# A change to a kernel

A Trainium2 kernel in raw Bass. Each change is traced through the code before it is run; then its result is given, and at the end why.

## The inputs

From the reference program:

~~~python
kernel_name = 'mk_xattn_ffn_d1_seqx_r8_e2d1ea'
~~~

The reference program's inputs, by name, type and shape:

~~~text
x: float32 [4, 256, 128]
ctx_768: float32 [4, 1601, 96]
L0_xattn_Wq: float32 [128, 512]
L0_xattn_Wk: float32 [96, 512]
L0_xattn_Wv: float32 [96, 512]
L0_xattn_Wo: float32 [512, 128]
L0_xattn_bo: float32 [128]
L0_ffn_router_w: float32 [128, 8]
L0_ffn_router_b: float32 [8]
L0_ffn_sw1: float32 [128, 256]
L0_ffn_sb1: float32 [256]
L0_ffn_sw2: float32 [256, 128]
L0_ffn_sb2: float32 [128]
L0_ffn_rw1: float32 [8, 128, 256]
L0_ffn_rb1: float32 [8, 256]
L0_ffn_rw2: float32 [8, 256, 128]
L0_ffn_rb2: float32 [8, 128]
~~~

## The kernel

This version passes the check below. Parts that the changes do not touch are left out, as marked.

~~~python
from contextlib import ExitStack
import concourse.bass as bass
from concourse import mybir
P = 128
WARM = 22
TOP = 2
RING = 3
LAG = 2
MOST = 2
LEAD = 1.8
SLOTS = 6
ALU = mybir.AluOpType
ACT = mybir.ActivationFunctionType
F32 = mybir.dt.float32
F32R = mybir.dt.float32r
AX = mybir.AxisListType
LN_EPS = 1e-5
def key_units(chunks):
    return [list(range(c, min(c + 2, chunks))) for c in range(0, chunks, 2)]
COST = {"max": 1.3, "v": 0.2, "g": 2.4, "shift": 1.2, "y": 1.0, "yt": 6.0, "xt": 1.5, "sums": 4.0,
        "router": 2.0, "wrow": 1.0, "v0": 0.0, "stats": 2.0, "normal": 1.0, "xn": 2.4, "rank": 3.0}
def plan(batches, pairs, chunks, heads_per_pair, tiles, blocks, halves, experts):
    units = key_units(chunks)
    n_units = len(units)
    order = [(b, p) for b in range(batches) for p in range(pairs)]
    tasks = [("g", 0, 0)]
    n_v0 = 0
    late = []
    for n, (b, p) in enumerate(order):
        maxima = [("max", b, p, i, t, k) for i in range(heads_per_pair) for t in range(tiles)
                  for k in range(blocks)]
        put = dict(late)
# ... lines 33 to 38 left out
        for m, task in enumerate(maxima):
# ... lines 40 to 44 left out
                tasks.append(put[m])
        late = [(2, ("shift", b, p))]
        if n == 0:
            rest = [("v0", c) for c in range(n_v0, chunks)]
            tasks += rest[:2] + [("shift", b, p)] + rest[2:]
            start = len(tasks)
            late = []
        if n + 1 == len(order):
            tasks.append(("shift", b, p))
    last_of = {t: n + 1 for n, t in enumerate(tasks)}
    flush = {4: {1: 8, 3: 4, 5: 4}, 6: {1: 8, 5: 8}}[SLOTS]
    sums_at = {4: 3, 6: 5}[SLOTS]
    behind = {(sums_at, 1): [("ring", ("sums",))], (6, 1): [("ring", ("y",))], (0, 2): [("ring", ("yt",))],
              (2, 2): [("norm",)], (3, 2): [("ring", ("xt",))], (4, 2): [("ring", ("router",)), ("exp",)],
              (5, 2): [("rank",)], (6, 2): [("best",)], (2, 3): [("ring", ("wrow",))]}
    main, held = [], []
    for n, (b, p) in enumerate(order):
        for u, unit in enumerate(units):
# ... lines 63 to 89 left out
                    elif qp == pairs - 1 and (qb + 1) % (batches // halves) == 0:
                        main.append(("ring", (name, half)) if x[0] == "ring" else (name, half))
    main += held + [("take", order[-1])]
    def cost(x):
        return COST[x[1][0]] if x[0] == "ring" else COST.get(x[0], 0.0)
    steps = sum(kind == "scores" for kind, _ in main)
    spread = steps * (batches * pairs - LEAD) / (batches * pairs)
    total = sum(COST[t[0]] for t in tasks[start:]) + sum(cost(x) for x in main)
    def event(task):
        return (task[0], task[1]) if task[0] in ("v0", "stats", "normal") else ("ring", task)
    out, done, step, spent, last = [event(t) for t in tasks[:start]], start, 0, 0.0, None
    for x in main:
        kind, w = x
        if kind == "scores":
            step += 1
        if kind == "scores" or kind == "values" and last != "values":
            need = last_of[("shift", w[0], w[1])] if kind == "scores" else 0
            put = 0
            while done < len(tasks) and (done < need or put < MOST and spent + COST[tasks[done][0]] / 2 < total * step / spread):
                out.append(event(tasks[done]))
                spent += COST[tasks[done][0]]
                done += 1
                put += 1
        out.append(x)
        spent += cost(x)
        last = kind
    return out
def plan_experts(experts, chunks, halves, last_pair):
    b = last_pair[0]
    last = halves - 1
    amid = {2: [("ring", ("y", b))], 4: [("ring", ("xt", b))], 5: [("ring", ("router", last))]}
    behind = {0: [("ring", ("sums",) + last_pair)], 2: [("ring", ("yt", b))], 3: [("norm", b)],
              5: [("exp", last)], 6: [("rank", last)], 7: [("best", last)]}
    out, n, waiting = [], 0, []
    for h in range(halves):
        for turn, e in enumerate([experts] + list(range(experts))):
            if e < experts:
                out.append(("ring", ("spread", h, e)))
            new = list(range(n, n + chunks))
            out += [("first", i) for i in new]
            out += [("weigh", i) for i in new if e < experts]
            if h == 0:
                out += amid.get(turn, [])
            if h == 1 and turn == 0:
                out.append(("ring", ("wrow", last)))
            out += [("split", i) for i in new]
            waiting.append(new)
            if len(waiting) > LAG:
                out += [("second", i) for i in waiting.pop(0)]
            if h and turn == LAG - 1:
                out.append(("out", h - 1))
            if h and turn == LAG:
                out.append(("back", h - 1))
            if h == 0:
                out += behind.get(turn, [])
            n += chunks
    return (out + [("second", i) for new in waiting for i in new]
            + [("out", halves - 1), ("back", halves - 1)])
def build(nc, x, ctxT, WqkT, Wv, Wo, bo, router_w, router_b, sw1, sb1, sw2, sb2, rw1, rb1, rw2, rb2, out):
    B, S, D = x.shape
    C, L = ctxT.shape[1:]
    INNER = Wv.shape[1]
    E, _, H = rw1.shape
    DH = 64
    HEADS = INNER // DH
    PAIRS = HEADS // 2
    T = S // P
    NT = B * T
    FULL = L // P
    REST = L - FULL * P
    CH = FULL + 1
    UNITS = key_units(CH)
    NU = len(UNITS)
    ROWC = C
    BLOCKS = 4
    BW = -(-L // BLOCKS)
    BW += BW % 2
    SCALE = float(DH) ** -0.5
    NE = E + 1
    HK = H // P
    HALF = 512
    NHALF = B * S // HALF
    TH = HALF // P
    WLO = 32
    assert D == P and 2 * DH == P and 0 < REST <= P and C + 1 <= P
    steps = plan(B, PAIRS, CH, 2, T, BLOCKS, NHALF, NE) + plan_experts(E, HK, NHALF, (B - 1, PAIRS - 1))
    ring_list = [w for kind, w in steps if kind == "ring"]
    ring_no = {w: k for k, w in enumerate(ring_list)}
    dve_no = {w: k for k, w in enumerate(w for w in ring_list if w[0] != "v")}
    act_no = {w: k for k, w in enumerate(w for w in ring_list if w[0] == "v")}
    def quarter(i):
        return slice(i * BW, min((i + 1) * BW, L))
    def unit_no(b, p, u):
        return (b * PAIRS + p) * NU + u
    with ExitStack() as ctx:
        def sb(name, shape, dt=F32):
            return ctx.enter_context(nc.sbuf_tensor(name, shape, dt))
        def sem(name):
            return ctx.enter_context(nc.semaphore(name))
        ident = sb("ident", [P, P])
        x_sb = sb("x_sb", [P, NT, D])
        x1 = x_sb
        xn = sb("xn", [P, NT, D])
        stats = sb("stats", [P, NT, 6])
# ... lines 194 to 200 left out
        ctx_raw = raw[0:C, 0:L]
# ... lines 202 to 207 left out
        g_hi, g_lo = g_hi_all[0:C + 1], g_lo_all[0:C]
        early = sb("early", [P, NT * P])
        wqk_sb = early[:, 0:PAIRS * (P + C)]
        wqT = early[:, 0:PAIRS * P].rearrange("p (c d) -> p c d", c=PAIRS)
        wkT = early[:, PAIRS * P:PAIRS * (P + C)].rearrange("p (c d) -> p c d", c=PAIRS)
        wv_hi = sb("wv_hi", [C, INNER], F32R)
        wv_lo = sb("wv_lo", [C, INNER], F32R)
        m_all = sb("m", [D, 2, HEADS, C], F32R)
        m_hi, m_lo = m_all[:, 0], m_all[:, 1]
# ... lines 217 to 220 left out
        wv_sb = probs[0:C, SLOTS - 1, 0, :]
# ... lines 222 to 233 left out
        w2_hi = sb("w2_hi", [P, NE, HK, D], F32R)
# ... lines 235 to 239 left out
        b2_rows = sb("b2_rows", [P, D])
# ... lines 241 to 251 left out
        wrow = early[:].rearrange("p (t r) -> p t r", t=NT)
        wT = sb("wT", [P, B * S], F32R)
        w_hi = sb("w_hi", [P, TH, E], F32R)
        outT = xn[:].rearrange("p (h t) d -> p h (t d)", h=NHALF)
        out_sb = x_sb
        HID = (B * PAIRS * NU - (6 if SLOTS == 6 else 4)) % SLOTS
        hid = probs[:, HID:HID + 2].rearrange("p a b c -> p (a b) c")
        HIDW = (HID + 2) % SLOTS
        hid_w = probs[:, HIDW:HIDW + 2].rearrange("p a b c -> p (a b) c")
        hid_hi, hid_lo = (t[:].rearrange("p a h s -> p (a h s)").rearrange("p (n c) -> p n c", c=HALF)
                          for t in (g_hi_all, g_lo_all))
        SPLITS = hid_hi.shape[1]
        def w2_lo(e):
            per = L // (HK * D)
            t = (ctxT_hi_all, ctxT_lo_all)[e // per]
            return t[:, B % 2, e % per * HK * D:(e % per + 1) * HK * D].rearrange("p (k d) -> p k d", k=HK)
        ps = ctx.enter_context(nc.psum_tensor("ps", [P, 8, 512], F32))
        def s_bank(n, c):
            return ps[:, 2 * (n % 2) + c, :]
        def ring(k):
            return ps[:, 4 + k % RING, :]
        o_bank = ps[:, 4 + RING, 0:S]
        HB = 3
        def out_bank(h):
            return ps[:, (7, 3)[h % 2], :]
        ctx_hi_ready, ctx_lo_ready = sem("ctx_hi_ready"), sem("ctx_lo_ready")
        wv_hi_ready, w2_hi_ready = sem("wv_hi_ready"), sem("w2_hi_ready")
        g_hi_ready, rden_ready, ranked = sem("g_hi_ready"), sem("rden_ready"), sem("ranked")
        wrow_zero = sem("wrow_zero")
        v_taken = sem("v_taken")
        s_wqk, s_x0, s_x, s_wv = sem("loaded_wqk"), sem("loaded_x0"), sem("loaded_x"), sem("loaded_wv")
        s_ctx = [sem(f"loaded_ctx{b}") for b in range(B)]
        s_wo, s_bias, s_w1, s_w2 = sem("loaded_wo"), sem("loaded_bias"), sem("loaded_w1"), sem("loaded_w2")
        s_rw, s_b2 = sem("loaded_router"), sem("loaded_b2")
# ... lines 286 to 291 left out
        setup_filled = sem("setup_filled")
        setup_taken = sem("setup_taken")
# ... lines 294 to 296 left out
        ring_taken = sem("ring_taken")
# ... lines 298 to 304 left out
        first_ready = sem("first_ready")
# ... lines 306 to 308 left out
        w2_split = sem("w2_split")
        w2_done = sem("w2_done")
        outT_taken = sem("outT_taken")
        back_filled, out_ready, s_out = sem("back_filled"), sem("out_ready"), sem("stored")
        def taken(w):
            return (v_taken, act_no[w] + 1) if w[0] == "v" else (ring_taken, dve_no[w] + 1)
        def activations(n):
            return (hid if items[n][1] == E else hid_w)[:, n % 4, :]
        def m_parts(i):
            hp = PAIRS // 2
            hi, lo = (m.rearrange("p (a two) c -> p two a c", two=2)[:, :, i * hp:(i + 1) * hp, :]
                      for m in (m_hi, m_lo))
            return hi, lo, ps[:, (2, 0)[i]:(4, 2)[i], 0:hp * C].rearrange("p two (a c) -> p two a c", a=hp)
        block = ctx.enter_context(nc.Block())
        items = [(h, e, k) for h in range(NHALF) for e in [E] + list(range(E)) for k in range(HK)]
        NI = len(items)
        LAST_LO = NI - HK
# ... lines 326 to 329 left out
        LAST_UNIT = B * PAIRS * NU
        LAST_PAIR = (B - 1, PAIRS - 1)
        HID_UNITS = LAST_UNIT - 4 if SLOTS == 6 else LAST_UNIT - 2
        HID_SUMS = (B * PAIRS - 1) * (NU - 1) + HID_UNITS - (LAST_UNIT - NU) - 1
        assert HID + 2 <= SLOTS and HIDW + 2 <= SLOTS and (HID_UNITS - 1) % SLOTS == HID + 1
        def add_probabilities(ops, engine, then_own, w):
            b, p, u, _ = w
            n, pair = unit_no(b, p, u), b * PAIRS + p
            acc = psum_keys[:, pair % 2]
            if u == 0:
                return
            engine.wait_ge(summed, pair * (NU - 1) + u - 1)
            engine.wait_ge(probs_ready, n + 1)
            pr = probs[:, n % SLOTS]
            if u == 1:
                if pair >= 2:
                    engine.wait_ge(ring_filled, ring_no[("sums",) + divmod(pair - 2, PAIRS)] + 1)
                ops.tensor_tensor(acc, probs[:, (n - 1) % SLOTS], pr, ALU.add).then_inc(summed, 1)
            elif u < NU - 1:
                ops.tensor_tensor(acc, acc, pr, ALU.add).then_inc(summed, 1)
            else:
                then_own(ops.tensor_tensor(acc[:, 0], acc[:, 0], acc[:, 1], ALU.add))
                ops.tensor_tensor(acc[0:REST, 0], acc[0:REST, 0], pr[0:REST, 0], ALU.add).then_inc(summed, 1)
        @block.sync
        def _(sp):
            xv = x_sb[:].rearrange("p (b j) d -> p b (j d)", j=T)
            xd = x.rearrange("b (p j) d -> p b (j d)", j=T)
            def load_ctx(b):
                if b:
                    sp.wait_ge(ctx_lo_ready, BLOCKS * b)
                sp.dma_start(ctx_raw, ctxT[b]).then_inc(s_ctx[b], 16)
            sp.dma_start(xv[:, 0:1], xd[:, 0:1]).then_inc(s_x0, 16)
            sp.dma_start(wqk_sb, WqkT).then_inc(s_wqk, 16)
            load_ctx(0)
            sp.dma_start(wv_sb, Wv).then_inc(s_wv, 16)
            sp.dma_start(xv[:, 1:B], xd[:, 1:B]).then_inc(s_x, 16)
            sp.dma_start(w1_sb[:, 0:E], rw1.rearrange("e d h -> d e h")).then_inc(s_w1, 16)
            sp.dma_start(w1_sb[:, E], sw1).then_inc(s_w1, 16)
            sp.dma_start(rw_sb[:], router_w).then_inc(s_rw, 16)
            sp.dma_start(rb_sb[:], router_b.rearrange("(o e) -> o e", o=1).to_broadcast([P, E])).then_inc(s_rw, 16)
            sp.dma_start(bias_rows[0:E * HK], rb1.rearrange("e (k p) -> (e k) p", p=P)).then_inc(s_bias, 16)
            sp.dma_start(bias_rows[E * HK:NE * HK], sb1.rearrange("(k p) -> k p", p=P)).then_inc(s_bias, 16)
            sp.dma_start(bias_rows[NE * HK:NE * HK + 1], bo.rearrange("(k p) -> k p", p=P)).then_inc(s_bias, 16)
            sp.dma_start(wo_sb[:], Wo.rearrange("(c p) d -> p c d", p=P)).then_inc(s_wo, 16)
            load_ctx(1)
            sp.wait_ge(pool_done, 4)
            sp.dma_start(b2_rows[0:E], rb2).then_inc(s_b2, 16)
            sp.dma_start(b2_rows[WLO:WLO + E], rb2).then_inc(s_b2, 16)
            sp.dma_start(b2_rows[E:E + 1], sb2.rearrange("(o d) -> o d", o=1)).then_inc(s_b2, 16)
            for b in range(2, B):
                load_ctx(b)
            sp.wait_ge(ctx_lo_ready, BLOCKS * B)
            sp.dma_start(w2_sb[:, 0:E], rw2.rearrange("e (k p) d -> p e k d", p=P)).then_inc(s_w2, 16)
            sp.dma_start(w2_sb[:, E], sw2.rearrange("(k p) d -> p k d", p=P)).then_inc(s_w2, 16)
            for h in range(NHALF):
                sp.wait_ge(out_ready, h + 1)
                bb = HALF // S
                sp.dma_start(out[h * bb:(h + 1) * bb].rearrange("b (p j) d -> p b (j d)", j=T),
                             out_sb[:, h * TH:(h + 1) * TH, :].rearrange("p (b j) d -> p b (j d)", j=T)
                             ).then_inc(s_out, 16)
            sp.wait_ge(s_out, 16 * NHALF)
        @block.gpsimd
        def _(pool):
            g = nc.gpsimd
            done = [0]
            def own(ins):
                done[0] += 1
                ins.then_inc(pool_done, 1)
            def then_own(ins):
                own(ins)
                pool.wait_ge(pool_done, done[0])
            def inverse_roots(tiles, round_no):
                pool.wait_ge(var_ready, round_no)
                g.tensor_tensor(rstd[:, tiles], veps[:, tiles], neg_half[:, tiles], ALU.pow).then_inc(rstd_ready, 1)
# ... lines 404 to 411 left out
            def low_part(b, i):
                pool.wait_ge(ctx_hi_ready, BLOCKS * b + i + 1)
                cs = quarter(i)
                g.tensor_tensor(ctxT_lo[:, b % 2, cs], ctx_raw[:, cs], ctxT_hi[0:C, b % 2, cs].bitcast(F32),
                                ALU.subtract).then_inc(ctx_lo_ready, 1)
# ... lines 417 to 433 left out
            then_own(g.tensor_copy(rw_hi[:], rw_sb[:]))
            g.tensor_tensor(w1_lo[:], w1_sb, w1_hi[:].bitcast(F32), ALU.subtract).then_inc(w_split, 1)
            g.tensor_tensor(rw_lo[:], rw_sb[:], rw_hi[:].bitcast(F32), ALU.subtract).then_inc(w_split, 1)
            pool.wait_ge(setup_filled, 2)
            g.memset(wrow, 0.0).then_inc(wrow_zero, 1)
            pool.wait_ge(wrow_zero, 1)
            g.memset(wrow[:, :, E:E + 1], 1.0).then_inc(wrow_zero, 1)
            pool.wait_ge(w_split, 3)
            pool.wait_ge(wrow_zero, 2)
            for kind, w in steps:
# ... lines 444 to 471 left out
        @block.scalar
        def _(act):
            def high_part(b, i):
                act.wait_ge(s_ctx[b], 16)
                if b >= 2:
                    act.wait_ge(scores_ready, unit_no(b - 1, 0, 0))
                cs = quarter(i)
                nc.scalar.copy(ctxT_hi[0:C, b % 2, cs], ctx_raw[:, cs]).then_inc(ctx_hi_ready, 1)
            for i in range(2):
                act.wait_ge(setup_filled, i + 1)
                hi, _, src = m_parts(i)
                nc.scalar.copy(hi, src).then_inc(first_ready, 1)
            act.wait_ge(setup_filled, 3)
            nc.scalar.copy(xnT_hi[:, 0:S], ps[:, 7, 0:S]).then_inc(first_ready, 1)
            for i in range(BLOCKS):
                high_part(0, i)
                if i == 0:
                    act.wait_ge(s_wv, 16)
                    nc.scalar.copy(wv_hi[:], wv_sb).then_inc(wv_hi_ready, 1)
            for kind, w in steps:
                if kind == "ctx":
                    high_part(*w)
                elif kind == "ring" and w[0] == "v":
                    b, c = w[1:]
# ... lines 496 to 550 left out
        def _(dve):
            v = nc.vector
            count = [0]
            def then_own(ins):
                count[0] += 1
                ins.then_inc(dve_done, 1)
                dve.wait_ge(dve_done, count[0])
            def halves(hi, lo, src, signal):
                then_own(v.tensor_copy(hi, src))
                v.tensor_tensor(lo, src, hi.bitcast(F32), ALU.subtract).then_inc(signal, 1)
            def moments(src, tiles):
                for t in tiles:
                    ins = v.bn_stats(stats[:, t, :], src[:, t, :])
                then_own(ins)
                for t in tiles:
                    ins = v.bn_aggr(mv[:, t, :], stats[:, t, :])
                then_own(ins)
                ts = slice(tiles[0], tiles[-1] + 1)
                v.tensor_scalar(veps[:, ts], mv[:, ts, 1], LN_EPS, None, ALU.add).then_inc(var_ready, 1)
            def normal(src, tiles, round_no):
                dve.wait_ge(rstd_ready, round_no)
                for t in tiles:
                    ins = v.tensor_scalar(xn[:, t, :], src[:, t, :], mv[:, t, 0:1], rstd[:, t:t + 1],
                                          ALU.subtract, ALU.mult)
                ins.then_inc(xn_ready, 1)
            dve.wait_ge(s_x0, 16)
            moments(x_sb, range(T))
            normal(x_sb, range(T), 1)
            dve.wait_ge(first_ready, 1)
            hi, lo, src = m_parts(0)
            v.tensor_tensor(lo, src, hi.bitcast(F32), ALU.subtract).then_inc(setup_taken, 1)
            dve.wait_ge(first_ready, 3)
            v.tensor_tensor(xnT_lo[:, 0:S], ps[:, 7, 0:S], xnT_hi[:, 0:S].bitcast(F32), ALU.subtract
                            ).then_inc(setup_taken, 1)
            hi, lo, src = m_parts(1)
            v.tensor_tensor(lo, src, hi.bitcast(F32), ALU.subtract).then_inc(setup_taken, 1)
            for kind, w in steps:
                if kind == "scores" and w[:2] == LAST_PAIR and w[3] == len(UNITS[w[2]]) - 1:
                    add_probabilities(v, dve, then_own, w)
                if kind == "ring" and w[0] != "v":
                    k = ring_no[w]
# ... lines 592 to 639 left out
                    elif w[0] == "router":
                        if b == 0:
                            dve.wait_ge(s_rw, 32)
                        v.tensor_tensor(logit[:], src[:, 0:TH * E].rearrange("p (t e) -> p t e", e=E),
                                        rb_sb[:].unsqueeze(1).to_broadcast([P, TH, E]), ALU.add).then_inc(ring_taken, 1)
                        dve.wait_ge(*taken(w))
                        v.tensor_reduce(neg_lmax[:], logit[:], AX.X, ALU.max, negate=True).then_inc(logit_ready, 1)
                    elif w[0] == "wrow":
                        v.tensor_copy(wT[:, b * HALF:(b + 1) * HALF], src).then_inc(ring_taken, 1)
                elif kind == "norm":
                    normal(x1, range(w * T, (w + 1) * T), B + w + 1)
# ... lines 651 to 681 left out
                    ins = v.tensor_tensor(hid_w[:, n % 4, :], ring(ring_no[("spread", h, e)]), hid[:, n % 4, :],
                                          ALU.mult)
# ... lines 684 to 703 left out
                                        hid_hi[:, n % SPLITS, :].bitcast(F32), ALU.subtract
                                        ).then_inc(hid_lo_ready, 1)
                elif kind == "out":
                    dve.wait_ge(w2_done, NI // NHALF * (w + 1))
                    v.tensor_copy(outT[:, w, :], out_bank(w)).then_inc(outT_taken, 1)
                elif kind == "back":
                    dve.wait_ge(back_filled, w + 1)
                    v.tensor_tensor(out_sb[:, w * TH:(w + 1) * TH, :],
                                    out_bank(w).rearrange("p (t d) -> p t d", t=TH),
                                    x1[:, w * TH:(w + 1) * TH, :], ALU.add).then_inc(out_ready, 1)
        @block.tensor
        def _(pe):
            mm, turn = nc.tensor.matmul, nc.tensor.transpose
            idr = ident[:]
            def three(dst, a_hi, a_lo, b_hi, b_lo, start=True, stop=True):
                mm(dst, a_hi, b_hi, start=start, stop=False)
                mm(dst, a_hi, b_lo, start=False, stop=False)
                return mm(dst, a_lo, b_hi, start=False, stop=stop)
            pe.wait_ge(pool_done, 1)
            for _ in range(WARM):
                mm(ps[0:DH, 4, 0:DH], ones[:], ones[:], start=True, stop=True)
            pe.wait_ge(s_wqk, 16)
            for h in range(HEADS):
                r = DH * (h % 2)
                i, j = divmod(h, HEADS // 2)
                ins = mm(ps[:, (2, 0)[i] + h % 2, (j // 2) * C:(j // 2 + 1) * C], wqT[r:r + DH, h // 2, :],
                         wkT[r:r + DH, h // 2, :], start=True, stop=True)
                if h % (HEADS // 2) == HEADS // 2 - 1:
                    ins.then_inc(setup_filled, 1)
            pe.wait_ge(consts_ready, 1)
            pe.wait_ge(xn_ready, 1)
            for t in range(T):
                ins = turn(ps[:, 7, t * P:(t + 1) * P], xn[:, t, :], idr)
            ins.then_inc(setup_filled, 1)
            def ring_free(k):
                if k >= RING:
                    pe.wait_ge(*taken(ring_list[k - RING]))
            for kind, w in steps:
                if kind == "ring":
# ... lines 743 to 755 left out
                            ins = turn(dst[:, (t1 - t0) * P:(t1 - t0) * P + nb], bias_rows[:, :], idr[0:nb, 0:nb])
                    elif w[0] == "g":
                        if b == 0:
                            pe.wait_ge(setup_taken, 2 if w[2] < PAIRS // 2 else 3)
                        if b and w[2] == 0:
                            pe.wait_ge(*taken(("xn", 1)))
                        for i in range(2):
                            h = 2 * w[2] + i
# ... lines 764 to 811 left out
                        pe.wait_ge(w_ready, b + 1)
                        for t in range(TH):
                            ins = turn(dst[:, t * P:(t + 1) * P], wrow[:, b * TH + t, :], idr)
                    elif w[0] == "spread":
                        h, e = w[1:]
                        pe.wait_ge(*taken(("wrow", h)))
                        ins = mm(dst, select[:, e:e + 1].to_broadcast([P, P]), wT[:, h * HALF:(h + 1) * HALF],
                                 start=True, stop=True)
                    ins.then_inc(ring_filled, 1)
                elif kind == "scores":
                    b, p, u, j = w
                    n, c = unit_no(b, p, u), UNITS[u][j]
                    if n == 0 and j == 0:
# ... lines 825 to 880 left out
                    three(ps[:, n % HB, :], w1_hi[:, e, ks], w1_lo[:, e, ks], xnT_hi[:, q], xnT_lo[:, q]
                          ).then_inc(h_ready, 1)
                elif kind == "second":
                    n, (h, e, k) = w, items[w]
                    per = NI // NHALF
                    acc = out_bank(h)
                    if n % per == 0:
                        pe.wait_ge(o_raw_ready, B * PAIRS)
                        pe.wait_ge(s_b2, 48)
                        pe.wait_ge(w2_split, NE)
                        pe.wait_ge(*taken(("wrow", h)))
                        mm(acc, b2_rows[:], wT[:, h * HALF:(h + 1) * HALF].bitcast(F32), start=True, stop=False)
                    pe.wait_ge(hid_lo_ready, n + 1)
                    three(acc, w2_hi[:, e, k, :], w2_lo(e)[:, k, :], hid_hi[:, n % SPLITS, :],
                          hid_lo[:, n % SPLITS, :], start=False, stop=(n % per == per - 1)).then_inc(w2_done, 1)
                elif kind == "back":
                    pe.wait_ge(outT_taken, w + 1)
                    for t in range(TH):
                        ins = turn(out_bank(w)[:, t * P:(t + 1) * P], outT[:, w, t * P:(t + 1) * P], idr)
                    ins.then_inc(back_filled, 1)
_INS = ["x", "ctx_T", "WqkT", "L0_xattn_Wv", "L0_xattn_Wo", "L0_xattn_bo",
        "L0_ffn_router_w", "L0_ffn_router_b", "L0_ffn_sw1", "L0_ffn_sb1", "L0_ffn_sw2", "L0_ffn_sb2",
        "L0_ffn_rw1", "L0_ffn_rb1", "L0_ffn_rw2", "L0_ffn_rb2"]
def kernel(**inputs):
# ... lines 905 to 910 left out
    given = dict(inputs)
    given["ctx_T"] = _np.transpose(inputs["ctx_768"], (0, 2, 1))
    wq, wk = _np.asarray(inputs["L0_xattn_Wq"]).T, _np.asarray(inputs["L0_xattn_Wk"]).T
    given["WqkT"] = _np.concatenate([w.reshape(-1, 128, w.shape[1]).transpose(1, 0, 2).reshape(128, -1)
                                     for w in (wq, wk)], axis=1)
    for name in _INS:
        a = _np.ascontiguousarray(given[name])
        arrays[f"in_{name}_dram"] = a
        args.append(nc.dram_tensor(f"in_{name}_dram", a.shape, _mybir.dt.from_np(a.dtype), kind="ExternalInput").ap())
    shape = inputs["x"].shape
    out = nc.dram_tensor("out_0_dram", shape, _mybir.dt.from_np(_np.dtype("float32")), kind="ExternalOutput").ap()
# ... lines 922 to 925 left out
~~~

## The check

Each version is built for the chip and then run in the instruction-level simulator with its race detector on. The run must end, and the outputs must be finite and agree with the reference within bounds. A version can fail by a data race, a semaphore race, a deadlock, NaN or inf, wrong values, a read of memory that it has not written, or a refusal by the build. The simulator fills memory that was never written with NaN and refuses most reads of bytes that still belong to an earlier tile. The race detector takes semaphore waits and drains, with what follows from them, as order. Queue order serves between TensorE's matmuls and transposes, except in the row-tile case below; on another engine it does not order a compute instruction's write after an earlier compute instruction's read, whatever the distance. It also counts as data races, when nothing orders them, two engines on one PSUM bank and 32-partition quadrant, reads included; two matmuls from different row tiles of one tiling mode into one bank and quadrant; and two Pool instructions in which different Q7 cores both read or both write the same 16 partitions, the cores being counted from each operand's start partition. A wait on an engine's compute instruction covers its earlier compute instructions. Most reads of SBUF or PSUM bytes last written under another tensor's name are refused, padding included.

## Change 1, to the kernel above

~~~diff
--- before.py
+++ after.py
@@ -6,8 +6,7 @@
 TOP = 2
 RING = 3
 LAG = 2
-MOST = 2
-LEAD = 1.8
+LEAD = 1.5
 SLOTS = 6
 ALU = mybir.AluOpType
 ACT = mybir.ActivationFunctionType
@@ -17,8 +16,11 @@
 LN_EPS = 1e-5
 def key_units(chunks):
     return [list(range(c, min(c + 2, chunks))) for c in range(0, chunks, 2)]
-COST = {"max": 1.3, "v": 0.2, "g": 2.4, "shift": 1.2, "y": 1.0, "yt": 6.0, "xt": 1.5, "sums": 4.0,
-        "router": 2.0, "wrow": 1.0, "v0": 0.0, "stats": 2.0, "normal": 1.0, "xn": 2.4, "rank": 3.0}
+PE_US = {"scores": 0.7, "v": 0.7, "values": 0.43, "max": 0.19, "g": 0.71, "shift": 0.44, "sums": 0.43, "y": 1.75,
+         "yt": 0.22, "xt": 0.22, "xn": 0.5, "router": 1.35, "wrow": 0.44}
+DVE_US = {"max": 0.51, "g": 1.45, "shift": 0.72, "sums": 2.3, "y": 0.5, "yt": 1.8, "norm": 1.6, "xt": 0.95,
+          "xn": 1.5, "router": 0.5, "rank": 2.6, "wrow": 0.7, "stats": 1.3, "normal": 1.6}
+EXP_US, COPY_US, TILING_US, HOP_US = 1.0, 0.6, 0.2, 0.08
 def plan(batches, pairs, chunks, heads_per_pair, tiles, blocks, halves, experts):
     units = key_units(chunks)
     n_units = len(units)
@@ -45,6 +47,7 @@
                 tasks.append(put[m])
         late = [(2, ("shift", b, p))]
         if n == 0:
+            tasks.insert(4, ("m", 1))
             rest = [("v0", c) for c in range(n_v0, chunks)]
             tasks += rest[:2] + [("shift", b, p)] + rest[2:]
             start = len(tasks)
@@ -54,9 +57,9 @@
     last_of = {t: n + 1 for n, t in enumerate(tasks)}
     flush = {4: {1: 8, 3: 4, 5: 4}, 6: {1: 8, 5: 8}}[SLOTS]
     sums_at = {4: 3, 6: 5}[SLOTS]
-    behind = {(sums_at, 1): [("ring", ("sums",))], (6, 1): [("ring", ("y",))], (0, 2): [("ring", ("yt",))],
-              (2, 2): [("norm",)], (3, 2): [("ring", ("xt",))], (4, 2): [("ring", ("router",)), ("exp",)],
-              (5, 2): [("rank",)], (6, 2): [("best",)], (2, 3): [("ring", ("wrow",))]}
+    behind = {(sums_at, 1): [("ring", ("sums",))], (0, 2): [("ring", ("y",))], (1, 2): [("ring", ("yt",))],
+              (2, 2): [("norm",)], (4, 2): [("ring", ("xt",))], (5, 2): [("ring", ("router",)), ("exp",)],
+              (6, 2): [("rank",), ("best",)], (3, 3): [("ring", ("wrow",))]}
     main, held = [], []
     for n, (b, p) in enumerate(order):
         for u, unit in enumerate(units):
@@ -90,36 +93,72 @@
                     elif qp == pairs - 1 and (qb + 1) % (batches // halves) == 0:
                         main.append(("ring", (name, half)) if x[0] == "ring" else (name, half))
     main += held + [("take", order[-1])]
-    def cost(x):
-        return COST[x[1][0]] if x[0] == "ring" else COST.get(x[0], 0.0)
-    steps = sum(kind == "scores" for kind, _ in main)
-    spread = steps * (batches * pairs - LEAD) / (batches * pairs)
-    total = sum(COST[t[0]] for t in tasks[start:]) + sum(cost(x) for x in main)
     def event(task):
-        return (task[0], task[1]) if task[0] in ("v0", "stats", "normal") else ("ring", task)
-    out, done, step, spent, last = [event(t) for t in tasks[:start]], start, 0, 0.0, None
+        return task if task[0] in ("v0", "stats", "normal", "m") else ("ring", task)
+    out, done = [event(t) for t in tasks[:start]], start
+    pe = dve = act = 0.0
+    free, exp_end, max_end, shift_end = [0.0] * RING, {}, {}, {}
+    n_exp = 0
+    index = {w: n for n, w in enumerate(order)}
+    def ready(task):
+        return max_end.get(task[1:3], 0.0) if task[0] == "shift" else 0.0
+    def put(x):
+        nonlocal pe, dve, act
+        out.append(x)
+        name, w = x[1][0] if x[0] == "ring" else x[0], x[1]
+        if x[0] == "ring":
+            pe = max(pe, free[-RING], ready(w)) + PE_US[name]
+            if name == "v":
+                act = max(act, pe + HOP_US) + COPY_US
+                free.append(act + HOP_US)
+                return
+        if name in DVE_US:
+            dve = max(dve, pe + HOP_US) + DVE_US[name] if x[0] == "ring" else dve + DVE_US[name]
+        if x[0] == "ring":
+            free.append(dve + HOP_US)
+        if name == "max":
+            max_end[w[1:3]] = dve + 0.3
+        if name == "shift":
+            shift_end[w[1:3]] = dve + HOP_US
+    last = None
     for x in main:
         kind, w = x
-        if kind == "scores":
-            step += 1
         if kind == "scores" or kind == "values" and last != "values":
             need = last_of[("shift", w[0], w[1])] if kind == "scores" else 0
-            put = 0
-            while done < len(tasks) and (done < need or put < MOST and spent + COST[tasks[done][0]] / 2 < total * step / spread):
-                out.append(event(tasks[done]))
-                spent += COST[tasks[done][0]]
+            n = index[w[0], w[1]] + (w[2] + 1) / n_units + LEAD
+            while done < len(tasks):
+                task = tasks[done]
+                pair = task[1] * pairs + task[2] if len(task) > 2 else 0
+                at = max(free[-RING], ready(task)) if event(task)[0] == "ring" else pe
+                if done >= need and (at > pe or pair > n):
+                    break
+                put(event(task))
                 done += 1
-                put += 1
-        out.append(x)
-        spent += cost(x)
+        if kind == "scores":
+            unit = w[:3]
+            if w[3] == 0:
+                pe = max(pe, shift_end.get((w[0], w[1]), 0.0), exp_end.get(n_exp - 2, 0.0))
+            pe += PE_US["scores"]
+            if w[3] == len(units[w[2]]) - 1:
+                act = max(act, pe + HOP_US) + EXP_US
+                exp_end[n_exp] = act + HOP_US
+                n_exp += 1
+            out.append(x)
+        elif kind == "values":
+            pe += PE_US["values"] + (TILING_US if last != "values" else 0.0)
+            out.append(x)
+        else:
+            put(x)
         last = kind
     return out
 def plan_experts(experts, chunks, halves, last_pair):
     b = last_pair[0]
     last = halves - 1
-    amid = {2: [("ring", ("y", b))], 4: [("ring", ("xt", b))], 5: [("ring", ("router", last))]}
+    per = (experts + 1) * chunks
+    parts = [(None,)] * last + [(0, 1)]
+    amid = {2: [("ring", ("y", b))], 5: [("ring", ("xt", b))], 6: [("ring", ("router", last))]}
     behind = {0: [("ring", ("sums",) + last_pair)], 2: [("ring", ("yt", b))], 3: [("norm", b)],
-              5: [("exp", last)], 6: [("rank", last)], 7: [("best", last)]}
+              6: [("exp", last)], 7: [("rank", last), ("best", last)]}
     out, n, waiting = [], 0, []
     for h in range(halves):
         for turn, e in enumerate([experts] + list(range(experts))):
@@ -130,21 +169,24 @@
             out += [("weigh", i) for i in new if e < experts]
             if h == 0:
                 out += amid.get(turn, [])
+            out += [("split", i) for i in new]
             if h == 1 and turn == 0:
                 out.append(("ring", ("wrow", last)))
-            out += [("split", i) for i in new]
             waiting.append(new)
             if len(waiting) > LAG:
-                out += [("second", i) for i in waiting.pop(0)]
+                out += [("second", (i, part)) for i in waiting.pop(0) for part in parts[i // per]]
             if h and turn == LAG - 1:
-                out.append(("out", h - 1))
+                out.append(("out", (h - 1, None)))
             if h and turn == LAG:
-                out.append(("back", h - 1))
+                out.append(("ring", ("back", h - 1, None)))
             if h == 0:
                 out += behind.get(turn, [])
             n += chunks
-    return (out + [("second", i) for new in waiting for i in new]
-            + [("out", halves - 1), ("back", halves - 1)])
+    rest = [i for new in waiting for i in new]
+    out += [("second", (i, 0)) for i in rest] + [("out", (last, 0))]
+    out += [("second", (i, 1)) for i in rest[:-chunks]] + [("ring", ("back", last, 0))]
+    out += [("second", (i, 1)) for i in rest[-chunks:]]
+    return out + [("out", (last, 1)), ("ring", ("back", last, 1))]
 def build(nc, x, ctxT, WqkT, Wv, Wo, bo, router_w, router_b, sw1, sb1, sw2, sb2, rw1, rb1, rw2, rb2, out):
     B, S, D = x.shape
     C, L = ctxT.shape[1:]
@@ -175,8 +217,9 @@
     steps = plan(B, PAIRS, CH, 2, T, BLOCKS, NHALF, NE) + plan_experts(E, HK, NHALF, (B - 1, PAIRS - 1))
     ring_list = [w for kind, w in steps if kind == "ring"]
     ring_no = {w: k for k, w in enumerate(ring_list)}
-    dve_no = {w: k for k, w in enumerate(w for w in ring_list if w[0] != "v")}
-    act_no = {w: k for k, w in enumerate(w for w in ring_list if w[0] == "v")}
+    sorts = [[w for w in ring_list if w[0] == name] for name in ("v", "back")]
+    sorts.append([w for w in ring_list if w[0] not in ("v", "back")])
+    nth = {w: k for some in sorts for k, w in enumerate(some)}
     def quarter(i):
         return slice(i * BW, min((i + 1) * BW, L))
     def unit_no(b, p, u):
@@ -208,8 +251,8 @@
         g_hi, g_lo = g_hi_all[0:C + 1], g_lo_all[0:C]
         early = sb("early", [P, NT * P])
         wqk_sb = early[:, 0:PAIRS * (P + C)]
-        wqT = early[:, 0:PAIRS * P].rearrange("p (c d) -> p c d", c=PAIRS)
-        wkT = early[:, PAIRS * P:PAIRS * (P + C)].rearrange("p (c d) -> p c d", c=PAIRS)
+        by_pair = wqk_sb.rearrange("p (c d) -> p c d", c=PAIRS)
+        wqT, wkT = by_pair[:, :, 0:P], by_pair[:, :, P:P + C]
         wv_hi = sb("wv_hi", [C, INNER], F32R)
         wv_lo = sb("wv_lo", [C, INNER], F32R)
         m_all = sb("m", [D, 2, HEADS, C], F32R)
@@ -252,7 +295,7 @@
         wrow = early[:].rearrange("p (t r) -> p t r", t=NT)
         wT = sb("wT", [P, B * S], F32R)
         w_hi = sb("w_hi", [P, TH, E], F32R)
-        outT = xn[:].rearrange("p (h t) d -> p h (t d)", h=NHALF)
+        outT = xn[:].rearrange("p t d -> p (t d)")
         out_sb = x_sb
         HID = (B * PAIRS * NU - (6 if SLOTS == 6 else 4)) % SLOTS
         hid = probs[:, HID:HID + 2].rearrange("p a b c -> p (a b) c")
@@ -272,8 +315,10 @@
             return ps[:, 4 + k % RING, :]
         o_bank = ps[:, 4 + RING, 0:S]
         HB = 3
-        def out_bank(h):
-            return ps[:, (7, 3)[h % 2], :]
+        def out_bank(h, part):
+            return ps[:, 3, :] if part is None else ps[:, (4 + RING, 3)[part], 0:S]
+        def tokens(h, part):
+            return slice(h * HALF, (h + 1) * HALF) if part is None else slice(h * HALF + part * S, h * HALF + part * S + S)
         ctx_hi_ready, ctx_lo_ready = sem("ctx_hi_ready"), sem("ctx_lo_ready")
         wv_hi_ready, w2_hi_ready = sem("wv_hi_ready"), sem("w2_hi_ready")
         g_hi_ready, rden_ready, ranked = sem("g_hi_ready"), sem("rden_ready"), sem("ranked")
@@ -309,16 +354,19 @@
         w2_split = sem("w2_split")
         w2_done = sem("w2_done")
         outT_taken = sem("outT_taken")
-        back_filled, out_ready, s_out = sem("back_filled"), sem("out_ready"), sem("stored")
+        acc_done, out_ready, s_out = sem("acc_done"), sem("out_ready"), sem("stored")
         def taken(w):
-            return (v_taken, act_no[w] + 1) if w[0] == "v" else (ring_taken, dve_no[w] + 1)
+            if w[0] == "v":
+                return v_taken, nth[w] + 1
+            if w[0] == "back":
+                return out_ready, nth[w] + 1
+            return ring_taken, nth[w] + 1
         def activations(n):
             return (hid if items[n][1] == E else hid_w)[:, n % 4, :]
         def m_parts(i):
-            hp = PAIRS // 2
-            hi, lo = (m.rearrange("p (a two) c -> p two a c", two=2)[:, :, i * hp:(i + 1) * hp, :]
-                      for m in (m_hi, m_lo))
-            return hi, lo, ps[:, (2, 0)[i]:(4, 2)[i], 0:hp * C].rearrange("p two (a c) -> p two a c", a=hp)
+            bank, n = ((0, 1), (2, PAIRS - 1))[i]
+            hi, lo = (m.rearrange("p (a two) c -> p two a c", two=2)[:, :, i:i + n, :] for m in (m_hi, m_lo))
+            return hi, lo, ps[:, bank:bank + 2, 0:n * C].rearrange("p two (a c) -> p two a c", a=n)
         block = ctx.enter_context(nc.Block())
         items = [(h, e, k) for h in range(NHALF) for e in [E] + list(range(E)) for k in range(HK)]
         NI = len(items)
@@ -357,11 +405,14 @@
             def load_ctx(b):
                 if b:
                     sp.wait_ge(ctx_lo_ready, BLOCKS * b)
-                sp.dma_start(ctx_raw, ctxT[b]).then_inc(s_ctx[b], 16)
+                for i in range(1 if b else BLOCKS):
+                    cs = slice(0, L) if b else quarter(i)
+                    sp.dma_start(ctx_raw[:, cs], ctxT[b][:, cs]).then_inc(s_ctx[b], 16)
             sp.dma_start(xv[:, 0:1], xd[:, 0:1]).then_inc(s_x0, 16)
-            sp.dma_start(wqk_sb, WqkT).then_inc(s_wqk, 16)
+            sp.dma_start(early[:, 0:P + C], WqkT[:, 0:P + C]).then_inc(s_wqk, 16)
             load_ctx(0)
             sp.dma_start(wv_sb, Wv).then_inc(s_wv, 16)
+            sp.dma_start(early[:, P + C:PAIRS * (P + C)], WqkT[:, P + C:PAIRS * (P + C)]).then_inc(s_wqk, 16)
             sp.dma_start(xv[:, 1:B], xd[:, 1:B]).then_inc(s_x, 16)
             sp.dma_start(w1_sb[:, 0:E], rw1.rearrange("e d h -> d e h")).then_inc(s_w1, 16)
             sp.dma_start(w1_sb[:, E], sw1).then_inc(s_w1, 16)
@@ -381,13 +432,17 @@
             sp.wait_ge(ctx_lo_ready, BLOCKS * B)
             sp.dma_start(w2_sb[:, 0:E], rw2.rearrange("e (k p) d -> p e k d", p=P)).then_inc(s_w2, 16)
             sp.dma_start(w2_sb[:, E], sw2.rearrange("(k p) d -> p k d", p=P)).then_inc(s_w2, 16)
-            for h in range(NHALF):
-                sp.wait_ge(out_ready, h + 1)
-                bb = HALF // S
-                sp.dma_start(out[h * bb:(h + 1) * bb].rearrange("b (p j) d -> p b (j d)", j=T),
-                             out_sb[:, h * TH:(h + 1) * TH, :].rearrange("p (b j) d -> p b (j d)", j=T)
-                             ).then_inc(s_out, 16)
-            sp.wait_ge(s_out, 16 * NHALF)
+            n = 0
+            for kind, w in steps:
+                if kind == "ring" and w[0] == "back":
+                    n += 1
+                    sp.wait_ge(out_ready, n)
+                    t = tokens(*w[1:])
+                    b0, b1 = t.start // S, t.stop // S
+                    sp.dma_start(out[b0:b1].rearrange("b (p j) d -> p b (j d)", j=T),
+                                 out_sb[:, b0 * T:b1 * T, :].rearrange("p (b j) d -> p b (j d)", j=T)
+                                 ).then_inc(s_out, 16)
+            sp.wait_ge(s_out, 16 * n)
         @block.gpsimd
         def _(pool):
             g = nc.gpsimd
@@ -434,7 +489,7 @@
             then_own(g.tensor_copy(rw_hi[:], rw_sb[:]))
             g.tensor_tensor(w1_lo[:], w1_sb, w1_hi[:].bitcast(F32), ALU.subtract).then_inc(w_split, 1)
             g.tensor_tensor(rw_lo[:], rw_sb[:], rw_hi[:].bitcast(F32), ALU.subtract).then_inc(w_split, 1)
-            pool.wait_ge(setup_filled, 2)
+            pool.wait_ge(setup_filled, 3)
             g.memset(wrow, 0.0).then_inc(wrow_zero, 1)
             pool.wait_ge(wrow_zero, 1)
             g.memset(wrow[:, :, E:E + 1], 1.0).then_inc(wrow_zero, 1)
@@ -472,24 +527,26 @@
         @block.scalar
         def _(act):
             def high_part(b, i):
-                act.wait_ge(s_ctx[b], 16)
+                act.wait_ge(s_ctx[b], 16 if b else 16 * (i + 1))
                 if b >= 2:
                     act.wait_ge(scores_ready, unit_no(b - 1, 0, 0))
                 cs = quarter(i)
                 nc.scalar.copy(ctxT_hi[0:C, b % 2, cs], ctx_raw[:, cs]).then_inc(ctx_hi_ready, 1)
-            for i in range(2):
-                act.wait_ge(setup_filled, i + 1)
-                hi, _, src = m_parts(i)
-                nc.scalar.copy(hi, src).then_inc(first_ready, 1)
-            act.wait_ge(setup_filled, 3)
+            act.wait_ge(setup_filled, 1)
+            hi, _, src = m_parts(0)
+            nc.scalar.copy(hi, src).then_inc(first_ready, 1)
+            act.wait_ge(setup_filled, 2)
             nc.scalar.copy(xnT_hi[:, 0:S], ps[:, 7, 0:S]).then_inc(first_ready, 1)
             for i in range(BLOCKS):
                 high_part(0, i)
-                if i == 0:
-                    act.wait_ge(s_wv, 16)
-                    nc.scalar.copy(wv_hi[:], wv_sb).then_inc(wv_hi_ready, 1)
+            act.wait_ge(s_wv, 16)
+            nc.scalar.copy(wv_hi[:], wv_sb).then_inc(wv_hi_ready, 1)
             for kind, w in steps:
-                if kind == "ctx":
+                if kind == "m":
+                    act.wait_ge(setup_filled, 3)
+                    hi, _, src = m_parts(1)
+                    nc.scalar.copy(hi, src).then_inc(first_ready, 1)
+                elif kind == "ctx":
                     high_part(*w)
                 elif kind == "ring" and w[0] == "v":
                     b, c = w[1:]
@@ -579,12 +636,14 @@
             dve.wait_ge(first_ready, 1)
             hi, lo, src = m_parts(0)
             v.tensor_tensor(lo, src, hi.bitcast(F32), ALU.subtract).then_inc(setup_taken, 1)
-            dve.wait_ge(first_ready, 3)
+            dve.wait_ge(first_ready, 2)
             v.tensor_tensor(xnT_lo[:, 0:S], ps[:, 7, 0:S], xnT_hi[:, 0:S].bitcast(F32), ALU.subtract
                             ).then_inc(setup_taken, 1)
-            hi, lo, src = m_parts(1)
-            v.tensor_tensor(lo, src, hi.bitcast(F32), ALU.subtract).then_inc(setup_taken, 1)
             for kind, w in steps:
+                if kind == "m":
+                    dve.wait_ge(first_ready, 3)
+                    hi, lo, src = m_parts(1)
+                    v.tensor_tensor(lo, src, hi.bitcast(F32), ALU.subtract).then_inc(setup_taken, 1)
                 if kind == "scores" and w[:2] == LAST_PAIR and w[3] == len(UNITS[w[2]]) - 1:
                     add_probabilities(v, dve, then_own, w)
                 if kind == "ring" and w[0] != "v":
@@ -644,6 +703,11 @@
                                         rb_sb[:].unsqueeze(1).to_broadcast([P, TH, E]), ALU.add).then_inc(ring_taken, 1)
                         dve.wait_ge(*taken(w))
                         v.tensor_reduce(neg_lmax[:], logit[:], AX.X, ALU.max, negate=True).then_inc(logit_ready, 1)
+                    elif w[0] == "back":
+                        t = tokens(*w[1:])
+                        t0, t1 = t.start // P, t.stop // P
+                        v.tensor_tensor(out_sb[:, t0:t1, :], src[:, 0:(t1 - t0) * P].rearrange("p (t d) -> p t d", d=D),
+                                        x1[:, t0:t1, :], ALU.add).then_inc(out_ready, 1)
                     elif w[0] == "wrow":
                         v.tensor_copy(wT[:, b * HALF:(b + 1) * HALF], src).then_inc(ring_taken, 1)
                 elif kind == "norm":
@@ -704,13 +768,12 @@
                                         hid_hi[:, n % SPLITS, :].bitcast(F32), ALU.subtract
                                         ).then_inc(hid_lo_ready, 1)
                 elif kind == "out":
-                    dve.wait_ge(w2_done, NI // NHALF * (w + 1))
-                    v.tensor_copy(outT[:, w, :], out_bank(w)).then_inc(outT_taken, 1)
-                elif kind == "back":
-                    dve.wait_ge(back_filled, w + 1)
-                    v.tensor_tensor(out_sb[:, w * TH:(w + 1) * TH, :],
-                                    out_bank(w).rearrange("p (t d) -> p t d", t=TH),
-                                    x1[:, w * TH:(w + 1) * TH, :], ALU.add).then_inc(out_ready, 1)
+                    h, part = w
+                    if part == 0:
+                        dve.wait_ge(acc_done, 1)
+                    else:
+                        dve.wait_ge(w2_done, NI // NHALF * (h + 1))
+                    v.tensor_copy(outT[:, tokens(h, part)], out_bank(h, part)).then_inc(outT_taken, 1)
         @block.tensor
         def _(pe):
             mm, turn = nc.tensor.matmul, nc.tensor.transpose
@@ -722,14 +785,15 @@
             pe.wait_ge(pool_done, 1)
             for _ in range(WARM):
                 mm(ps[0:DH, 4, 0:DH], ones[:], ones[:], start=True, stop=True)
+            def product_of_weights(i):
+                for p in ((0,), range(1, PAIRS))[i]:
+                    for r in range(2):
+                        rows, j = slice(DH * r, DH * r + DH), p - i
+                        ins = mm(ps[:, 2 * i + r, j * C:(j + 1) * C], wqT[rows, p, :], wkT[rows, p, :],
+                                 start=True, stop=True)
+                ins.then_inc(setup_filled, 1)
             pe.wait_ge(s_wqk, 16)
-            for h in range(HEADS):
-                r = DH * (h % 2)
-                i, j = divmod(h, HEADS // 2)
-                ins = mm(ps[:, (2, 0)[i] + h % 2, (j // 2) * C:(j // 2 + 1) * C], wqT[r:r + DH, h // 2, :],
-                         wkT[r:r + DH, h // 2, :], start=True, stop=True)
-                if h % (HEADS // 2) == HEADS // 2 - 1:
-                    ins.then_inc(setup_filled, 1)
+            product_of_weights(0)
             pe.wait_ge(consts_ready, 1)
             pe.wait_ge(xn_ready, 1)
             for t in range(T):
@@ -756,7 +820,7 @@
                             ins = turn(dst[:, (t1 - t0) * P:(t1 - t0) * P + nb], bias_rows[:, :], idr[0:nb, 0:nb])
                     elif w[0] == "g":
                         if b == 0:
-                            pe.wait_ge(setup_taken, 2 if w[2] < PAIRS // 2 else 3)
+                            pe.wait_ge(setup_taken, 3 if w[2] else 2)
                         if b and w[2] == 0:
                             pe.wait_ge(*taken(("xn", 1)))
                         for i in range(2):
@@ -812,12 +876,21 @@
                         pe.wait_ge(w_ready, b + 1)
                         for t in range(TH):
                             ins = turn(dst[:, t * P:(t + 1) * P], wrow[:, b * TH + t, :], idr)
+                    elif w[0] == "back":
+                        h, part = w[1:]
+                        pe.wait_ge(outT_taken, h + 1 + (part or 0))
+                        q = tokens(h, part)
+                        for t in range(q.start // P, q.stop // P):
+                            ins = turn(dst[:, t * P - q.start:(t + 1) * P - q.start], outT[:, t * P:(t + 1) * P], idr)
                     elif w[0] == "spread":
                         h, e = w[1:]
                         pe.wait_ge(*taken(("wrow", h)))
                         ins = mm(dst, select[:, e:e + 1].to_broadcast([P, P]), wT[:, h * HALF:(h + 1) * HALF],
                                  start=True, stop=True)
                     ins.then_inc(ring_filled, 1)
+                elif kind == "m":
+                    pe.wait_ge(s_wqk, 32)
+                    product_of_weights(1)
                 elif kind == "scores":
                     b, p, u, j = w
                     n, c = unit_no(b, p, u), UNITS[u][j]
@@ -881,23 +954,26 @@
                     three(ps[:, n % HB, :], w1_hi[:, e, ks], w1_lo[:, e, ks], xnT_hi[:, q], xnT_lo[:, q]
                           ).then_inc(h_ready, 1)
                 elif kind == "second":
-                    n, (h, e, k) = w, items[w]
+                    n, part = w
+                    h, e, k = items[n]
                     per = NI // NHALF
-                    acc = out_bank(h)
+                    acc, q = out_bank(h, part), tokens(h, part)
                     if n % per == 0:
                         pe.wait_ge(o_raw_ready, B * PAIRS)
                         pe.wait_ge(s_b2, 48)
                         pe.wait_ge(w2_split, NE)
+                        if h:
+                            pe.wait_ge(outT_taken, h)
                         pe.wait_ge(*taken(("wrow", h)))
-                        mm(acc, b2_rows[:], wT[:, h * HALF:(h + 1) * HALF].bitcast(F32), start=True, stop=False)
+                        mm(acc, b2_rows[:], wT[:, q].bitcast(F32), start=True, stop=False)
                     pe.wait_ge(hid_lo_ready, n + 1)
-                    three(acc, w2_hi[:, e, k, :], w2_lo(e)[:, k, :], hid_hi[:, n % SPLITS, :],
-                          hid_lo[:, n % SPLITS, :], start=False, stop=(n % per == per - 1)).then_inc(w2_done, 1)
-                elif kind == "back":
-                    pe.wait_ge(outT_taken, w + 1)
-                    for t in range(TH):
-                        ins = turn(out_bank(w)[:, t * P:(t + 1) * P], outT[:, w, t * P:(t + 1) * P], idr)
-                    ins.then_inc(back_filled, 1)
+                    cols = slice(q.start - h * HALF, q.stop - h * HALF)
+                    ins = three(acc, w2_hi[:, e, k, :], w2_lo(e)[:, k, :], hid_hi[:, n % SPLITS, cols],
+                                hid_lo[:, n % SPLITS, cols], start=False, stop=(n % per == per - 1))
+                    if part != 0:
+                        ins.then_inc(w2_done, 1)
+                    elif n == NI - 1:
+                        ins.then_inc(acc_done, 1)
 _INS = ["x", "ctx_T", "WqkT", "L0_xattn_Wv", "L0_xattn_Wo", "L0_xattn_bo",
         "L0_ffn_router_w", "L0_ffn_router_b", "L0_ffn_sw1", "L0_ffn_sb1", "L0_ffn_sw2", "L0_ffn_sb2",
         "L0_ffn_rw1", "L0_ffn_rb1", "L0_ffn_rw2", "L0_ffn_rb2"]
~~~

### Trace

1. Diff, in order.
 - Constants: `LEAD`, the timing tables, a new `put` scheduler, and a `("m", 1)` task at index 4.
 - `behind`: y, yt, xt, router and rank are moved.
 - `plan_experts`: "second" carries a part, "back" becomes a ring task, and the last half splits into parts 0 and 1.
 - `nth` replaces `dve_no`/`act_no`.
 - `by_pair` re-views `wqk_sb`.
 - `outT` is flat; `out_bank` uses bank 3 or banks 7 and 3.
 - `acc_done` replaces `back_filled`; `taken` gains "back".
 - `m_parts` uses banks 0-1, then 2 upward.
 - sync: `load_ctx(0)` becomes four DMAs on `s_ctx[0]`; WqkT becomes two DMAs on `s_wqk`; stores follow `steps`.
 - Pool waits `setup_filled` 3; ACT and DVE get an "m" step; PE gets `product_of_weights` and the "back" ring.

2. WARM and the first products. `mm(ps[0:DH, 4, ...])` is bank 4. `product_of_weights(0)` writes banks 0 and 1, columns 0 to C, for r=0 and r=1. The two row tiles (partitions 0-63, 64-127) go to different banks `2*i + r`, so they do not share one. For i=1, p=1..PAIRS-1 gives j=p-1, columns from 0, banks 2 and 3. `m_parts(1)` reads `ps[:, 2:4, 0:n*C]` with n=PAIRS-1, which matches. No row-tile conflict here.

3. `setup_filled`. PE order is product 0 (1), transposes of xn (2), "m" (3). ACT waits 1, then 2, then 3 in its "m" step; DVE waits `first_ready` 1, 2, 3. ACT produces `first_ready` 1 (m part 0), 2 (xnT_hi), 3 (m part 1). `setup_taken` runs 1, 2, 3, and in batch 0 "g" waits 2 for pair 0 and 3 otherwise. Is "m" ahead of the first "g" of pair 1? It is inserted at index 4, and `last_of` is built after the insertion; the exact place of g 1 is in left-out lines. Pool's memset of `wrow`, which aliases `early`, waits `setup_filled` 3, which follows the last reader of `wqT`. Closed by that wait.

4. Ring counts. `sorts` holds "v", "back" and the rest, so `nth` counts each class alone. "back" increments `out_ready` once each: with NHALF=2 the entries are (0,None), (1,0), (1,1), counts 1, 2, 3. The sync loop waits 1, 2, 3 and ends on `16*n`. `ring_free(k)` for a task three after a "back" waits `out_ready`. Consistent.

5. Output halves. Half 0 accumulates in bank 3, part None. `outT_taken` goes 1 for half 0, 2 for (1,0), 3 for (1,1); "back" waits `h + 1 + (part or 0)`: 1, 2, 3. Half 1's parts wait `outT_taken` 1 at the first item before the bias matmul into bank 7 or bank 3. Is bank 3 free of the early scores? `s_bank` covers banks 0-3, and the first "second" waits `o_raw_ready` B*PAIRS, which comes after the scores on the same PE queue; the ACT readers of the last scores come before the last probabilities, which the values product needs. `HB = 3` keeps hidden banks at 0-2. Closed by that wait.

6. Part 0 completion. Only `n == NI - 1` with part 0 increments `acc_done`, and DVE waits 1. Part 1 increments `w2_done`, NI//2 per half, so the last wait NI is reachable. Splits read by part 0 are read again by part 1 later, and `w2_done` is counted at the later reader. The hidden ring spare, `SPLITS`, is guarded in left-out lines.

7. The `by_pair` view. Host: `_np.concatenate([... for w in (wq, wk)], axis=1)` yields PAIRS blocks of q, each P wide, followed by PAIRS blocks of k, each C wide. This line is not in the diff. New view: pair p occupies columns `p*(P+C)` to `(p+1)*(P+C)`, q first. Question: does pair 0 get its key weights? `wkT[:, 0]` is columns 128 to 128+C, which on the host is q of pair 1. Pair 1's `wqT` starts at column P+C, inside the q blocks. With PAIRS above 1 the products mix wrong blocks. The values come out finite and wrong. This stands as a fault, seen only when outputs are compared.

8. The shared DMA semaphores. `load_ctx(0)` now runs, with no wait between, `sp.dma_start(ctx_raw[:, cs], ctxT[b][:, cs]).then_inc(s_ctx[b], 16)` for i=0..3. ACT waits `16 * (i + 1)`. At i=0 the wait is 16 while up to four DMAs are in flight, total 64. Which increments meet 16? The Trainium skill (DMA page) states that each of up to 16 engines posts its own +1, that completion is not FIFO per issuing engine, and that two DMAs in flight on one semaphore can let a wait pass before the first has landed. Eight engines of quarter 0 and eight of quarter 1 also make 16. Nothing else gates the copy of quarter 0: `setup_filled` 2 concerns wqk and x0.

9. The same test on `s_wqk`. DMA one, `early[:, 0:P + C]`, adds 16; DMA two is issued later on the same queue with no wait and adds 16. PE waits 16 before product 0 and 32 before product 1. The first wait can be met by a mixture. In the earlier code each partial stage had its own semaphore (`s_x0` against `s_x`, `s_ctx` per b), and the printed waits on shared ones (`s_rw` 32, `s_b2` 48) are for full totals. No line closes this.

10. Remaining places. The quarter DMAs cover `quarter(i)` to L together, so all of `ctx_raw` is written. `wv_hi` moves after four high parts with its own wait. `wT[:, q]` is sliced by tokens in both forms.

11. Weighing. Two faults stand: partial waits on semaphores that several in-flight DMAs raise (steps 8 and 9), and the key and query blocks misread (step 7). The first is met at the first `s_ctx`/`s_wqk` wait, while the run is checked; the second shows only in the compared output. A semaphore race is forecast first, with wrong values behind it if the detector accepts one queue's DMAs as ordered.

Verdict before the run: it fails with a semaphore race (chance of passing: 4 in 100).

### Result

The version failed with a semaphore race.

~~~text
SemaphoreRace: PE (I-2672) waits for semaphore $109 loaded_wqk >= 16, which can be met by SP (I-53) (incremented it to 16) and also by SP (I-59) (incremented it to 32): on hardware the wait may pass after either.
~~~

## Trying a fix

Step 9: PE's wait on loaded_wqk >= 16 is met by SP I-53 or I-59, both in flight. Step 8's s_ctx[0] waits share the slip, and step 7's host layout must interleave pairs. Each early DMA needs its own semaphore.

~~~diff
--- before.py
+++ after.py
@@ -327,4 +327,6 @@
         s_wqk, s_x0, s_x, s_wv = sem("loaded_wqk"), sem("loaded_x0"), sem("loaded_x"), sem("loaded_wv")
         s_ctx = [sem(f"loaded_ctx{b}") for b in range(B)]
+        s_quarter = [s_ctx[0]] + [sem(f"loaded_quarter{i}") for i in range(1, BLOCKS)]
+        s_wqk_rest = sem("loaded_wqk_rest")
         s_wo, s_bias, s_w1, s_w2 = sem("loaded_wo"), sem("loaded_bias"), sem("loaded_w1"), sem("loaded_w2")
         s_rw, s_b2 = sem("loaded_router"), sem("loaded_b2")
@@ -408,10 +410,10 @@
                 for i in range(1 if b else BLOCKS):
                     cs = slice(0, L) if b else quarter(i)
-                    sp.dma_start(ctx_raw[:, cs], ctxT[b][:, cs]).then_inc(s_ctx[b], 16)
+                    sp.dma_start(ctx_raw[:, cs], ctxT[b][:, cs]).then_inc(s_ctx[b] if b else s_quarter[i], 16)
             sp.dma_start(xv[:, 0:1], xd[:, 0:1]).then_inc(s_x0, 16)
             sp.dma_start(early[:, 0:P + C], WqkT[:, 0:P + C]).then_inc(s_wqk, 16)
             load_ctx(0)
             sp.dma_start(wv_sb, Wv).then_inc(s_wv, 16)
-            sp.dma_start(early[:, P + C:PAIRS * (P + C)], WqkT[:, P + C:PAIRS * (P + C)]).then_inc(s_wqk, 16)
+            sp.dma_start(early[:, P + C:PAIRS * (P + C)], WqkT[:, P + C:PAIRS * (P + C)]).then_inc(s_wqk_rest, 16)
             sp.dma_start(xv[:, 1:B], xd[:, 1:B]).then_inc(s_x, 16)
             sp.dma_start(w1_sb[:, 0:E], rw1.rearrange("e d h -> d e h")).then_inc(s_w1, 16)
@@ -528,5 +530,5 @@
         def _(act):
             def high_part(b, i):
-                act.wait_ge(s_ctx[b], 16 if b else 16 * (i + 1))
+                act.wait_ge(s_ctx[b] if b else s_quarter[i], 16)
                 if b >= 2:
                     act.wait_ge(scores_ready, unit_no(b - 1, 0, 0))
@@ -890,5 +892,5 @@
                     ins.then_inc(ring_filled, 1)
                 elif kind == "m":
-                    pe.wait_ge(s_wqk, 32)
+                    pe.wait_ge(s_wqk_rest, 16)
                     product_of_weights(1)
                 elif kind == "scores":
@@ -988,6 +990,6 @@
     given["ctx_T"] = _np.transpose(inputs["ctx_768"], (0, 2, 1))
     wq, wk = _np.asarray(inputs["L0_xattn_Wq"]).T, _np.asarray(inputs["L0_xattn_Wk"]).T
-    given["WqkT"] = _np.concatenate([w.reshape(-1, 128, w.shape[1]).transpose(1, 0, 2).reshape(128, -1)
-                                     for w in (wq, wk)], axis=1)
+    given["WqkT"] = _np.concatenate([w.reshape(-1, 128, w.shape[1]).transpose(1, 0, 2)
+                                     for w in (wq, wk)], axis=2).reshape(128, -1)
     for name in _INS:
         a = _np.ascontiguousarray(given[name])
~~~

Each partial wait now names one DMA and its full count of 16, so no other transfer can meet it. Concatenating on axis 2 before the reshape gives each pair P query columns and C key columns, as by_pair reads them. Four semaphores are added. The remaining risk is a hazard that the first message hid: the moved "m" step, the new scheduler or a left-out wait that still assumes the old order. Chance of passing: 66 in 100.

The patched version passed the check.

The run confirms that the patched version passes the check; it was not run on a chip. The patch cures the fault: each wait on the split loads now names one DMA, and both splits, of `ctx_raw` and of `WqkT`, stay in flight together. Nothing of the change is given up. The try says that each early DMA needs its own semaphore, which is stricter than the rule: if SP waited for the first load's full count before it issued the next on the same semaphore, they would be ordered too, but no longer in flight together. The hunks for `s_quarter` and for `axis=2` were not tested alone, so the pass does not show that the check needs them.

## Why change 1 failed

The rule that decides the case is in the message: a wait that either of two loads can meet does not show which one has landed. The DMA page of the Trainium skill gives the reason: each engine posts its own +1, and completion is not FIFO per issuing engine. Before the change `s_wqk` and each `s_ctx[b]` had one load and a wait for its full 16. On a chip PE could multiply stale bytes of `early`.

The trace in hindsight. Step 9 decided the case, and step 8 found the same fault on `s_ctx[0]`, which the message does not name. The result settles step 11's doubt for a wait on a semaphore that both loads raise: the detector does not take their increments as ordered by the queue. Step 7's second fault, query and key blocks misread by `by_pair`, follows from the printed host line, but no run showed it alone; the patched version concatenates on `axis=2`, so each pair's q and k lie side by side. Step 3's place of the second "g", step 5's source of `o_raw_ready` and step 6's guard of `SPLITS` rested on left-out lines. Step 6 is also wrong to give part 1 the `w2_done` increments of each half: in half 0 they come from part `None`, through `if part != 0:`. The total is still NI.

To carry over. When one load is split into several DMAs, check every wait on their common semaphore: a wait shows that its DMA has landed only if each increment that it does not count is ordered after the wait or after the increments that it counts. Issue from one queue gives no such order.
